# Graph attention layer with ELU, residual add and layer normalisation

A Trainium2 kernel in raw Bass, and a series of changes to it. Each change is traced through the code, then its result is given.

Sixteen graphs run in turn, fifteen in a `Fori` loop and the last unrolled, each in two passes over eight 128-row tiles. In the first pass the tensor engine transposes tiles of `x` and `adj` and multiplies by the split weights into four `acc` banks, while the scalar engine rounds each product into `wh_hi` and the vector engine forms `wh_lo`, the row scores and the edge counts. The second pass multiplies `adj_t` by `wh_lo` and `wh_hi` and, after `row_factors`, scales the rows, applies ELU, adds `x` and normalises, with gpsimd computing `rstd` and `shift`. The sync engine issues the loads and the scalar engine the stores. Order comes from semaphores whose counts rise through the whole run, including between dependent instructions of one engine.

## The reference

~~~python
import numpy as np
import jax
import jax.numpy as jnp
def _softmax(x, axis=-1):
    return jax.nn.softmax(x, axis=axis)
def _gelu(x):
    return jax.nn.gelu(x, approximate=True)
def _silu(x):
    return jax.nn.silu(x)
def _sigmoid(x):
    return jax.nn.sigmoid(x)
def _layernorm(x, axis=-1, eps=1e-5):
    m = jnp.mean(x, axis=axis, keepdims=True)
    v = jnp.var(x, axis=axis, keepdims=True)
    return (x - m) / jnp.sqrt(v + eps)
def _scatter_add(tgt, idx, src, axis=0):
    return tgt.at[idx].add(src)
def _segment_sum(src, seg, n):
    return jax.ops.segment_sum(src, seg, n)
kernel_name = 'mk_adj_resnorm_d1_adj_1024_8e1f95'
def setup_inputs(seed: int = 0):
    np.random.seed(seed)
    _w = jnp.asarray
    def _rec_inputs():
        import jax
        import jax.numpy as jnp
        _gk = jax.random.key(seed)
        x = -0.0002928 + 1 * jax.random.normal(jax.random.fold_in(_gk, 1), (16, 1024, 1024), jnp.float32)
        _a = jax.random.bernoulli(jax.random.fold_in(_gk, 2), 0.03125, (16, 1024, 1024))
        _a = jnp.logical_or(_a, jnp.swapaxes(_a, -1, -2))
        _a = jnp.logical_or(_a, jnp.eye(1024, dtype=bool))
        adj = _a.astype(jnp.int32)
        return x, adj
    x, adj = _rec_inputs()
    def _L0_gnn_setup():
        import jax, jax.numpy as jnp
        import numpy as np
        NEG_INF = -9000000000000000.0
        ALPHA = 0.2
        H, F = (16, 64)
        key = jax.random.key(seed)
        k1, k2, k3, k4, k5 = jax.random.split(key, 5)
        B, N, D = (8, 512, 1024)
        h = jax.random.normal(k1, (B, N, D), dtype=jnp.float32)
        adj = jax.random.randint(k2, (B, N, N), 0, 2, dtype=jnp.int32)
        adj_weight = jax.random.uniform(k3, (B, N, N), dtype=jnp.float32)
        W = jax.random.normal(k4, (1, D, D), dtype=jnp.float32) * (1.414 * (6.0 / (2 * D)) ** 0.5)
        a = jax.random.normal(k5, (1, H, 2 * F, 1), dtype=jnp.float32) * 0.1
        return {'h': h, 'adj': adj, 'adj_weight': adj_weight, 'W': W, 'a': a}
    _L0_gnn_all = _L0_gnn_setup()
    _L0_gnn_in = {k: v for k, v in _L0_gnn_all.items() if k in ('W', 'a', )}
    del _L0_gnn_all
    return {
        "x": x,
        "adj": adj,
        "L0_gnn_W": _L0_gnn_in["W"],
        "L0_gnn_a": _L0_gnn_in["a"],
    }
def reference(x, adj, L0_gnn_W, L0_gnn_a):
    import jax
    import jax.numpy as jnp
    def _L0_gnn_ref(h, adj, adj_weight, W, a):
        import jax, jax.numpy as jnp
        import numpy as np
        NEG_INF = -9000000000000000.0
        ALPHA = 0.2
        H, F = (16, 64)
        B, N, D = h.shape
        Wh = jnp.matmul(h, W)
        Wh = Wh.reshape(B, N, H, F).transpose(0, 2, 1, 3)
        Wh1 = jnp.matmul(Wh, a[:, :, :F, :])
        Wh2 = jnp.matmul(Wh, a[:, :, F:, :])
        e = jax.nn.leaky_relu(Wh1 + Wh2, negative_slope=ALPHA)
        mask = (adj == 0)[:, None, :, :]
        att = jnp.where(mask, NEG_INF, e)
        att = jax.nn.softmax(att, axis=-1)
        att = att * adj_weight[:, None, :, :]
        h_prime = jnp.matmul(att, Wh)
        h_prime = h_prime.transpose(0, 2, 1, 3).reshape(B, N, H * F)
        return jax.nn.elu(h_prime)
    x = _layernorm(x + _L0_gnn_ref(x, adj, adj, L0_gnn_W, L0_gnn_a), axis=-1)
    return x
_drawn_inputs = setup_inputs
def setup_inputs(seed=0):
    import zlib
    import numpy as np
    out = dict(_drawn_inputs(seed))
    spreads = {}
    factors = {}
    for name, (base, spread) in spreads.items():
        noise = np.random.default_rng([zlib.crc32(name.encode()), seed]).standard_normal(out[name].shape)
        drawn = base * np.exp(spread * noise) if base else spread * noise
        out[name] = jnp.asarray(drawn.astype(out[name].dtype))
    for name, factor in factors.items():
        out[name] = (out[name] * factor).astype(out[name].dtype)
    return out
~~~

## The kernel

This version passes the check below.

~~~python
from contextlib import ExitStack
import concourse.bass as bass
from concourse import mybir
F32 = mybir.dt.float32
F32R = mybir.dt.float32r
BF16 = mybir.dt.bfloat16
I32 = mybir.dt.int32
ALU = mybir.AluOpType
ACT = mybir.ActivationFunctionType
AX_X = mybir.AxisListType.X
P = 128
NEG_INF = -9000000000000000.0
LOWEST = -3.0e38
ALPHA = 0.2
EPS = 1e-5
def gat_resnorm_kernel(nc: bass.Bass, x: bass.AP, adj: bass.AP, w: bass.AP, a: bass.AP, out: bass.AP):
    B, N, D = x.shape
    H = a.shape[1]
    F = D // H
    TILES = N // P
    CHUNKS = D // P
    HALF = 512
    HALVES = D // HALF
    HH = H // HALVES
    BANKS = 4
    UNITS = 2 * TILES * HALVES
    SECOND = TILES * HALVES
    assert N == D and UNITS % BANKS == 0 and TILES == 8 and HALVES == 2
    with ExitStack() as ctx:
        def sb(name, shape, dt):
            return ctx.enter_context(nc.sbuf_tensor(name, shape, dt))
        def ps(name, shape, dt):
            return ctx.enter_context(nc.psum_tensor(name, shape, dt))
        def sem(name):
            return ctx.enter_context(nc.semaphore(name))
        w_hi = sb("w_hi", [P, CHUNKS, D], F32R)
        w_lo = sb("w_lo", [P, CHUNKS, D], F32R)
        wh_hi = sb("wh_hi", [P, TILES, D], F32R)
        wh_lo = sb("wh_lo", [P, TILES, D], F32R)
        adj_t = sb("adj_t", [P, TILES, N], F32R)
        xt_hi = sb("xt_hi", [P, 2, D], F32R)
        xt_lo = sb("xt_lo", [P, 2, D], F32R)
        x_in = sb("x_in", [P, 2, D], F32)
        adj_in = sb("adj_in", [P, N], F32)
        work = sb("work", [P, 3, D], F32)
        h_new = work[:, 0, :]
        rows = work[:, 1:3, :]
        a_sum = sb("a_sum", [P, D], F32)
        scrap = sb("scrap", [P, D], BF16)
        count_scrap = sb("count_scrap", [P, N], BF16)
        ident = sb("ident", [P, P], F32)
        score = sb("score", [P, TILES, H], F32)
        count = sb("count", [P, TILES], F32)
        absent = sb("absent", [P, TILES], F32)
        any_edge = sb("any_edge", [P, TILES], F32)
        all_edges = sb("all_edges", [P, TILES], F32)
        top = sb("top", [P, TILES, H], F32)
        below = sb("below", [P, 2, TILES, H], F32)
        weight = sb("weight", [P, 2, TILES, H], F32)
        total = sb("total", [P, TILES, H], F32)
        scale = sb("scale", [P, TILES, H], F32)
        row_sum = sb("row_sum", [P, 2], F32)
        neg_mean = sb("neg_mean", [P, 2], F32)
        sq_sum = sb("sq_sum", [P, 2], F32)
        variance = sb("variance", [P, 2], F32)
        rstd = sb("rstd", [P, 2], F32)
        shift = sb("shift", [P, 2], F32)
        per_feature = sb("per_feature", [P, 1], F32)
        eps = sb("eps", [P, 1], F32)
        minus_half = sb("minus_half", [P, 1], F32)
        acc = ps("acc", [P, BANKS, HALF], F32)
        xt_ps = ps("xt_ps", [P, CHUNKS, P], F32)
        adj_ps = ps("adj_ps", [P, TILES, P], F32)
        w_loaded = [sem(f"w_loaded{s}") for s in range(3)]
        w_split = sem("w_split")
        a_loaded = sem("a_loaded")
        a_summed = sem("a_summed")
        w_rounded = sem("w_rounded")
        zeroed = sem("zeroed")
        consts_ready = sem("consts_ready")
        x_loaded = [sem(f"x_loaded{s}") for s in range(2)]
        x_turned = sem("x_turned")
        xt_rounded = sem("xt_rounded")
        xt_split = sem("xt_split")
        adj_loaded = sem("adj_loaded")
        adj_cast = sem("adj_cast")
        adj_turned = sem("adj_turned")
        adj_t_ready = sem("adj_t_ready")
        adj_counted = sem("adj_counted")
        product_done = sem("product_done")
        bank_free = sem("bank_free")
        wh_rounded = sem("wh_rounded")
        wh_split = sem("wh_split")
        scored = sem("scored")
        exp_ready = sem("exp_ready")
        x_used = sem("x_used")
        relu_added = sem("relu_added")
        row_summed = sem("row_summed")
        mean_ready = sem("mean_ready")
        squares_ready = sem("squares_ready")
        below_ready = sem("below_ready")
        weight_ready = sem("weight_ready")
        dve_step = sem("dve_step")
        pool_step = sem("pool_step")
        act_step = sem("act_step")
        rstd_ready = sem("rstd_ready")
        normed = sem("normed")
        stored = [sem(f"stored{s}") for s in range(2)]
        x_rows = x.rearrange("b n d -> (b n) d")
        adj_rows = adj.rearrange("b n d -> (b n) d")
        out_rows = out.rearrange("b n d -> (b n) d")
        w_rows = w.rearrange("o k n -> (o k) n")
        a_row = a.rearrange("o h f l -> (o l) (h f)")
        block = ctx.enter_context(nc.Block())
        @block.sync
        def _(sp):
            def load_x(b, t, slot):
                sp.dma_start(x_in[:, slot, :], x_rows[bass.ds(b * N + t * P, P), :]).then_inc(x_loaded[slot], 16)
            def load_adj(b, t):
                sp.dma_start(adj_in[:, :].bitcast(I32), adj_rows[bass.ds(b * N + t * P, P), :])\
                  .then_inc(adj_loaded, 16)
            def load_w(c):
                sp.dma_start(work[:, c % 3, :], w_rows[c * P:(c + 1) * P, :]).then_inc(w_loaded[c % 3], 16)
            load_x(0, 0, 0)
            load_adj(0, 0)
            sp.dma_start(work[:, 1:3, :].rearrange("p t d -> p (t d)"),
                         a_row.to_broadcast([P, 2 * D])).then_inc(a_loaded, 16)
            load_w(0)
            sp.wait_ge(a_summed, 1)
            load_w(1)
            load_w(2)
            for c in range(3, CHUNKS):
                sp.wait_ge(w_split, c - 2)
                load_w(c)
            def graph(b, last):
                for t in range(TILES - 1):
                    if t != 1:
                        sp.wait_ge(x_turned, 8 * b + max(t, 1))
                    load_x(b, t + 1, t % 2)
                    sp.wait_ge(adj_turned, 8 * b + t + 1)
                    sp.wait_ge(adj_counted, 8 * b + t + 1)
                    load_adj(b, t + 1)
                if not last:
                    sp.wait_ge(adj_turned, 8 * b + TILES)
                    sp.wait_ge(adj_counted, 8 * b + TILES)
                    load_adj(b + 1, 0)
                for i in range(TILES - 1):
                    if i < 2:
                        sp.wait_ge(x_turned, 8 * b + TILES - 1 + i)
                    else:
                        sp.wait_ge(x_used, 8 * b + i - 1)
                    load_x(b, i, (i + 1) % 2)
                if not last:
                    sp.wait_ge(x_used, 8 * b + TILES - 2)
                    load_x(b + 1, 0, 0)
                sp.wait_ge(x_used, 8 * b + TILES - 1)
                load_x(b, TILES - 1, 1)
            with sp.Fori(0, B - 1) as b:
                graph(b, False)
            graph(B - 1, True)
        @block.tensor
        def _(pe):
            def turn_x(g, slot, loads, first=False):
                pe.wait_ge(x_loaded[slot], 16 * loads)
                if not first:
                    pe.wait_ge(xt_split, g)
                for c in range(CHUNKS):
                    last = nc.tensor.transpose(xt_ps[:, c, :], x_in[:, slot, c * P:(c + 1) * P], ident[:, :])
                last.then_inc(x_turned, 1)
            def turn_adj(b, t):
                pe.wait_ge(adj_cast, 8 * b + t + 1)
                if t:
                    pe.wait_ge(adj_t_ready, 8 * b + t)
                for j in range(TILES):
                    last = nc.tensor.transpose(adj_ps[:, j, :], adj_in[:, j * P:(j + 1) * P], ident[:, :])
                last.then_inc(adj_turned, 1)
            def make_wh(b, t, h):
                if True:
                    u = t * HALVES + h
                    cols = slice(h * HALF, (h + 1) * HALF)
                    pe.wait_ge(bank_free, UNITS * b + u + 1)
                    pe.wait_ge(xt_split, 8 * b + t + 1)
                    for c in range(CHUNKS):
                        if u == 0:
                            pe.wait_ge(w_split, c + 1)
                        hi = xt_hi[:, t % 2, c * P:(c + 1) * P]
                        lo = xt_lo[:, t % 2, c * P:(c + 1) * P]
                        bank = acc[:, u % BANKS, :]
                        nc.tensor.matmul(bank, lo, w_hi[:, c, cols], start=(c == 0), stop=False)
                        nc.tensor.matmul(bank, hi, w_lo[:, c, cols], start=False, stop=False)
                        last = nc.tensor.matmul(bank, hi, w_hi[:, c, cols], start=False, stop=(c == CHUNKS - 1))
                    last.then_inc(product_done, 1)
            def gather(b, i):
                pe.wait_ge(adj_t_ready, 8 * b + i + 1)
                for h in range(HALVES):
                    u = SECOND + i * HALVES + h
                    cols = slice(h * HALF, (h + 1) * HALF)
                    pe.wait_ge(bank_free, UNITS * b + u + 1)
                    for j in range(TILES):
                        if i == 0:
                            pe.wait_ge(wh_split, SECOND * b + j * HALVES + h + 1)
                        edges = adj_t[:, i, j * P:(j + 1) * P]
                        bank = acc[:, u % BANKS, :]
                        nc.tensor.matmul(bank, edges, wh_lo[:, j, cols], start=(j == 0), stop=False)
                        last = nc.tensor.matmul(bank, edges, wh_hi[:, j, cols], start=False, stop=(j == TILES - 1))
                    last.then_inc(product_done, 1)
            def graph(b, last):
                for t in range(TILES):
                    make_wh(b, t, 0)
                    if t < TILES - 1:
                        turn_x(8 * b + t + 1, t % 2, 8 * b + t // 2 + (2 if t % 2 == 0 else 1))
                    turn_adj(b, t)
                    make_wh(b, t, 1)
                for i in range(TILES):
                    if i == TILES - 1 and not last:
                        turn_x(8 * b + TILES, 0, 8 * b + 9)
                    gather(b, i)
            pe.wait_ge(consts_ready, 1)
            turn_x(0, 0, 1, first=True)
            with pe.Fori(0, B - 1) as b:
                graph(b, False)
            graph(B - 1, True)
        @block.scalar
        def _(act):
            def cast_adj(g):
                act.wait_ge(adj_loaded, 16 * (g + 1))
                nc.scalar.activation(adj_in[:, :], adj_in[:, :].bitcast(I32), ACT.Copy).then_inc(adj_cast, 1)
            def round_xt(g, slot):
                act.wait_ge(x_turned, g + 1)
                nc.scalar.activation(xt_hi[:, slot, :], xt_ps[:, :, :].rearrange("p c q -> p (c q)"), ACT.Copy)\
                    .then_inc(xt_rounded, 1)
            def round_wh(b, t, h):
                u = t * HALVES + h
                act.wait_ge(product_done, UNITS * b + u + 1)
                nc.scalar.activation(wh_hi[:, t, h * HALF:(h + 1) * HALF], acc[:, u % BANKS, :], ACT.Copy)\
                    .then_inc(wh_rounded, 1)
            def norm_squares(b, i):
                act.wait_ge(mean_ready, 8 * b + i + 1)
                nc.scalar.activation(scrap[:, :], rows[:, i % 2, :], ACT.Square, bias=neg_mean[:, i % 2:i % 2 + 1],
                                     accum_out=sq_sum[:, i % 2:i % 2 + 1]).then_inc(squares_ready, 1)
            def norm_store(b, i):
                s = i % 2
                act.wait_ge(rstd_ready, 8 * b + i + 1)
                nc.scalar.activation(rows[:, s, :], rows[:, s, :], ACT.Identity, bias=shift[:, s:s + 1],
                                     scale=rstd[:, s:s + 1]).then_inc(normed, 1)
                act.wait_ge(normed, 8 * b + i + 1)
                act.dma_start(out_rows[bass.ds(b * N + i * P, P), :], rows[:, s, :]).then_inc(stored[s], 16)
            def exp_neg_part(b, i, h):
                s = i % 2
                k = 16 * b + 2 * i + h
                part = rows[:, s, h * HALF:(h + 1) * HALF]
                act.wait_ge(bank_free, UNITS * b + SECOND + 2 * i + h + 1 + BANKS)
                nc.scalar.activation(part, h_new[:, h * HALF:(h + 1) * HALF], ACT.Relu, scale=-1.0)\
                    .then_inc(act_step, 1)
                act.wait_ge(act_step, k + 1)
                nc.scalar.activation(part, part, ACT.Exp, scale=-1.0).then_inc(exp_ready, 1)
            def graph(b, last):
                for t in range(TILES):
                    round_wh(b, t, 0)
                    if t < TILES - 1:
                        round_xt(8 * b + t + 1, (t + 1) % 2)
                    act.wait_ge(adj_turned, 8 * b + t + 1)
                    nc.scalar.activation(adj_t[:, t, :], adj_ps[:, :, :].rearrange("p j q -> p (j q)"), ACT.Copy)\
                        .then_inc(adj_t_ready, 1)
                    if t < TILES - 1 or not last:
                        cast_adj(8 * b + t + 1)
                    round_wh(b, t, 1)
                act.wait_ge(below_ready, b + 1)
                nc.scalar.activation(weight[:, :, :, :], below[:, :, :, :], ACT.Exp).then_inc(weight_ready, 1)
                for i in range(TILES):
                    if i == TILES - 1 and not last:
                        round_xt(8 * b + TILES, 0)
                    act.wait_ge(stored[i % 2], 64 * b + 16 * (i // 2) + 16)
                    exp_neg_part(b, i, 0)
                    if i:
                        norm_squares(b, i - 1)
                    exp_neg_part(b, i, 1)
                    if i:
                        norm_store(b, i - 1)
                norm_squares(b, TILES - 1)
                norm_store(b, TILES - 1)
            cast_adj(0)
            round_xt(0, 0)
            for c in range(CHUNKS):
                act.wait_ge(w_loaded[c % 3], 16 * (c // 3 + 1))
                nc.scalar.activation(w_hi[:, c, :], work[:, c % 3, :], ACT.Copy).then_inc(w_rounded, 1)
            act.wait_ge(w_split, CHUNKS)
            with act.Fori(0, B - 1) as b:
                graph(b, False)
            graph(B - 1, True)
            for s in range(2):
                act.wait_ge(stored[s], 16 * (B * TILES // 2 + 1))
        @block.vector
        def _(dve):
            def split_xt(g, slot):
                dve.wait_ge(xt_rounded, g + 1)
                nc.vector.tensor_tensor(xt_lo[:, slot, :], xt_ps[:, :, :].rearrange("p c q -> p (c q)"),
                                        xt_hi[:, slot, :].bitcast(F32), ALU.subtract).then_inc(xt_split, 1)
            def count_edges(b, t):
                dve.wait_ge(adj_cast, 8 * b + t + 1)
                if t:
                    dve.wait_ge(adj_counted, 8 * b + t)
                nc.vector.tensor_scalar(count_scrap[:, :], adj_in[:, :], 0.0, None, ALU.not_equal, ALU.add,
                                        accum_out=count[:, t:t + 1]).then_inc(adj_counted, 1)
            def split_wh(b, t, h):
                u = t * HALVES + h
                cols = slice(h * HALF, (h + 1) * HALF)
                bank = acc[:, u % BANKS, :]
                dve.wait_ge(wh_rounded, SECOND * b + u + 1)
                nc.vector.tensor_tensor(wh_lo[:, t, cols], bank, wh_hi[:, t, cols].bitcast(F32), ALU.subtract)\
                    .then_inc(wh_split, 1)
                nc.vector.tensor_tensor(h_new[:, cols], bank, a_sum[:, cols], ALU.mult).then_inc(bank_free, 1)
            def score_wh(b, t, h):
                u = t * HALVES + h
                dve.wait_ge(bank_free, UNITS * b + u + 1 + BANKS)
                nc.vector.tensor_reduce(score[:, t, h * HH:(h + 1) * HH],
                                        h_new[:, h * HALF:(h + 1) * HALF].rearrange("p (h f) -> p h f", f=F),
                                        AX_X, ALU.add).then_inc(scored, 1)
            STEPS = 16
            def row_factors(b):
                done = [0]
                def step(ins):
                    done[0] += 1
                    ins.then_inc(dve_step, 1)
                    dve.wait_ge(dve_step, STEPS * b + done[0])
                def per_head(v):
                    return v[:, :].unsqueeze(2).to_broadcast([P, TILES, H])
                e_part, n_part = below[:, 0, :, :], below[:, 1, :, :]
                p, q = weight[:, 0, :, :], weight[:, 1, :, :]
                dve.wait_ge(scored, SECOND * (b + 1))
                dve.wait_ge(adj_counted, 8 * (b + 1))
                step(nc.vector.scalar_tensor_tensor(out=score[:, :, :], in0=score[:, :, :], scalar=ALPHA,
                                                    in1=score[:, :, :], op0=ALU.mult, op1=ALU.max))
                step(nc.vector.tensor_scalar(any_edge[:, :], count[:, :], 0.0, None, ALU.is_gt))
                step(nc.vector.tensor_scalar(all_edges[:, :], count[:, :], float(N), None, ALU.is_ge))
                step(nc.vector.tensor_scalar(absent[:, :], count[:, :], -1.0, float(N), ALU.mult, ALU.add))
                step(nc.vector.tensor_tensor(score[:, :, :], score[:, :, :], per_head(any_edge), ALU.mult))
                step(nc.vector.tensor_scalar(any_edge[:, :], any_edge[:, :], -NEG_INF, NEG_INF, ALU.mult, ALU.add))
                step(nc.vector.tensor_tensor(score[:, :, :], score[:, :, :], per_head(any_edge), ALU.add))
                step(nc.vector.tensor_scalar(all_edges[:, :], all_edges[:, :], LOWEST, NEG_INF, ALU.mult, ALU.add))
                step(nc.vector.tensor_tensor(top[:, :, :], score[:, :, :], per_head(all_edges), ALU.max))
                step(nc.vector.tensor_tensor(e_part, score[:, :, :], top[:, :, :], ALU.subtract))
                step(nc.vector.tensor_scalar(n_part, top[:, :, :], -1.0, NEG_INF, ALU.mult, ALU.add))
                nc.vector.tensor_scalar(n_part, n_part, 0.0, None, ALU.min).then_inc(below_ready, 1)
                dve.wait_ge(weight_ready, b + 1)
                step(nc.vector.tensor_tensor(total[:, :, :], p, per_head(count), ALU.mult))
                step(nc.vector.tensor_tensor(q, q, per_head(absent), ALU.mult))
                step(nc.vector.tensor_tensor(total[:, :, :], total[:, :, :], q, ALU.add))
                step(nc.vector.reciprocal(total[:, :, :], total[:, :, :]))
                nc.vector.tensor_tensor(scale[:, :, :], p, total[:, :, :], ALU.mult).then_inc(dve_step, 1)
                dve.wait_ge(dve_step, STEPS * b + done[0] + 1)
                assert done[0] + 1 == STEPS
            nc.vector.memset(per_feature[:, :], 1.0 / D).then_inc(stored[0], 16)
            nc.vector.memset(eps[:, :], EPS).then_inc(stored[1], 16)
            nc.vector.memset(minus_half[:, :], -0.5).then_inc(bank_free, BANKS)
            dve.wait_ge(a_loaded, 16)
            pair = work[:, 1:3, :].rearrange("p t (h s f) -> p (t h) s f", s=2, f=F)
            nc.vector.tensor_tensor(a_sum[:, :].rearrange("p (h f) -> p h f", f=F), pair[:, :, 0, :],
                                    pair[:, :, 1, :], ALU.add).then_inc(a_summed, 1)
            split_xt(0, 0)
            for c in range(CHUNKS):
                dve.wait_ge(w_rounded, c + 1)
                nc.vector.tensor_tensor(w_lo[:, c, :], work[:, c % 3, :], w_hi[:, c, :].bitcast(F32),
                                        ALU.subtract).then_inc(w_split, 1)
            dve.wait_ge(w_split, CHUNKS)
            def graph(b, last):
                for t in range(TILES):
                    split_wh(b, t, 0)
                    score_wh(b, t, 0)
                    if t < TILES - 1:
                        split_xt(8 * b + t + 1, (t + 1) % 2)
                    count_edges(b, t)
                    split_wh(b, t, 1)
                    score_wh(b, t, 1)
                row_factors(b)
                for i in range(TILES):
                    s = i % 2
                    if i == TILES - 1 and not last:
                        split_xt(8 * b + TILES, 0)
                    for h in range(HALVES):
                        u = SECOND + i * HALVES + h
                        dve.wait_ge(product_done, UNITS * b + u + 1)
                        nc.vector.tensor_tensor(
                            h_new[:, h * HALF:(h + 1) * HALF].rearrange("p (h f) -> p h f", f=F),
                            acc[:, u % BANKS, :].rearrange("p (h f) -> p h f", f=F),
                            scale[:, i, h * HH:(h + 1) * HH].unsqueeze(2).to_broadcast([P, HH, F]),
                            ALU.mult).then_inc(bank_free, 1)
                    n = TILES - 1 + i if i < TILES - 1 else 2 * TILES - 1
                    slot = n % 2
                    loads = 8 * b + n // 2 + (2 if n % 2 == 0 else 1)
                    dve.wait_ge(bank_free, UNITS * b + SECOND + 2 * i + 2 + BANKS)
                    dve.wait_ge(x_loaded[slot], 16 * loads)
                    nc.vector.scalar_tensor_tensor(out=x_in[:, slot, :], in0=h_new, scalar=0.0,
                                                   in1=x_in[:, slot, :], op0=ALU.max, op1=ALU.add)\
                        .then_inc(relu_added, 1)
                    dve.wait_ge(relu_added, 8 * b + i + 1)
                    dve.wait_ge(exp_ready, 16 * b + 2 * i + 2)
                    nc.vector.scalar_tensor_tensor(out=rows[:, s, :], in0=rows[:, s, :], scalar=-1.0,
                                                   in1=x_in[:, slot, :], op0=ALU.add, op1=ALU.add,
                                                   accum_out=row_sum[:, s:s + 1]).then_inc(x_used, 1)
                    dve.wait_ge(x_used, 8 * b + i + 1)
                    nc.vector.tensor_scalar(neg_mean[:, s:s + 1], row_sum[:, s:s + 1], -1.0 / D, None, ALU.mult)\
                        .then_inc(mean_ready, 1)
            with dve.Fori(0, B - 1) as b:
                graph(b, False)
            graph(B - 1, True)
        @block.gpsimd
        def _(pool):
            nc.gpsimd.memset(ident[:, :], 0.0).then_inc(zeroed, 1)
            pool.wait_ge(zeroed, 1)
            nc.gpsimd.affine_select(out=ident[:, :], in_=ident[:, :], compare_op=ALU.not_equal, fill=1.0,
                                    base=0, pattern=[[-1, P]], channel_multiplier=1).then_inc(consts_ready, 1)
            pool.wait_ge(bank_free, BANKS)
            def tile(g, s):
                one = slice(s, s + 1)
                pool.wait_ge(squares_ready, g + 1)
                nc.gpsimd.tensor_tensor(variance[:, one], sq_sum[:, one], per_feature[:, :], ALU.mult)\
                    .then_inc(pool_step, 1)
                pool.wait_ge(pool_step, 3 * g + 1)
                nc.gpsimd.tensor_tensor(variance[:, one], variance[:, one], eps[:, :], ALU.add)\
                    .then_inc(pool_step, 1)
                pool.wait_ge(pool_step, 3 * g + 2)
                nc.gpsimd.tensor_tensor(rstd[:, one], variance[:, one], minus_half[:, :], ALU.pow)\
                    .then_inc(pool_step, 1)
                pool.wait_ge(pool_step, 3 * g + 3)
                nc.gpsimd.tensor_tensor(shift[:, one], neg_mean[:, one], rstd[:, one], ALU.mult)\
                    .then_inc(rstd_ready, 1)
            with pool.Fori(0, B * TILES, 2) as g:
                tile(g, 0)
                tile(g + 1, 1)
def kernel(x, adj, L0_gnn_W, L0_gnn_a):
    import numpy as _np
    import concourse.bacc as _bacc
    from concourse import mybir as _mybir
    from concourse.bass_utils import run_bass_kernel_spmd as _run
    nc = _bacc.Bacc("TRN2", target_bir_lowering=False, num_devices=1, dynamic_dma_scratch_size=4096)
    arrays, args = {}, []
    for name, value in (("x", x), ("adj", adj), ("W", L0_gnn_W), ("a", L0_gnn_a)):
        v = _np.ascontiguousarray(value)
        arrays[f"in_{name}"] = v
        args.append(nc.dram_tensor(f"in_{name}", v.shape, _mybir.dt.from_np(v.dtype), kind="ExternalInput").ap())
    args.append(nc.dram_tensor("out", arrays["in_x"].shape, _mybir.dt.float32, kind="ExternalOutput").ap())
    gat_resnorm_kernel(nc, *args)
    r = _run(nc, [arrays], core_ids=[0])
    return r.results[0]["out"]
~~~

## The check

Each version is built for the chip and then run in the instruction-level simulator with its race detector on. The run must end, and the outputs must be finite and agree with the reference within bounds. A version can fail by a data race (a PSUM bank conflict among them), a semaphore race, a deadlock, NaN or inf, wrong values, a read of memory that it has not written, or a refusal by the build. The simulator fills memory that was never written with NaN and refuses most reads of bytes that still belong to an earlier tile.

## Change 1, to the kernel above

~~~diff
--- before.py
+++ after.py
@@ -160,22 +160,20 @@
             graph(B - 1, True)
         @block.tensor
         def _(pe):
-            def turn_x(g, slot, loads, first=False):
+            def turn_x(g, slot, loads):
                 pe.wait_ge(x_loaded[slot], 16 * loads)
-                if not first:
-                    pe.wait_ge(xt_split, g)
+                pe.wait_ge(xt_split, g)
                 for c in range(CHUNKS):
                     last = nc.tensor.transpose(xt_ps[:, c, :], x_in[:, slot, c * P:(c + 1) * P], ident[:, :])
                 last.then_inc(x_turned, 1)
-            def turn_adj(b, t):
-                pe.wait_ge(adj_cast, 8 * b + t + 1)
-                if t:
-                    pe.wait_ge(adj_t_ready, 8 * b + t)
+            def turn_adj(g):
+                pe.wait_ge(adj_cast, g + 1)
+                pe.wait_ge(adj_t_ready, g)
                 for j in range(TILES):
                     last = nc.tensor.transpose(adj_ps[:, j, :], adj_in[:, j * P:(j + 1) * P], ident[:, :])
                 last.then_inc(adj_turned, 1)
-            def make_wh(b, t, h):
-                if True:
+            def make_wh(b, t):
+                for h in range(HALVES):
                     u = t * HALVES + h
                     cols = slice(h * HALF, (h + 1) * HALF)
                     pe.wait_ge(bank_free, UNITS * b + u + 1)
@@ -206,17 +204,16 @@
                     last.then_inc(product_done, 1)
             def graph(b, last):
                 for t in range(TILES):
-                    make_wh(b, t, 0)
                     if t < TILES - 1:
                         turn_x(8 * b + t + 1, t % 2, 8 * b + t // 2 + (2 if t % 2 == 0 else 1))
-                    turn_adj(b, t)
-                    make_wh(b, t, 1)
+                    turn_adj(8 * b + t)
+                    make_wh(b, t)
                 for i in range(TILES):
                     if i == TILES - 1 and not last:
                         turn_x(8 * b + TILES, 0, 8 * b + 9)
                     gather(b, i)
             pe.wait_ge(consts_ready, 1)
-            turn_x(0, 0, 1, first=True)
+            turn_x(0, 0, 1)
             with pe.Fori(0, B - 1) as b:
                 graph(b, False)
             graph(B - 1, True)
@@ -229,11 +226,6 @@
                 act.wait_ge(x_turned, g + 1)
                 nc.scalar.activation(xt_hi[:, slot, :], xt_ps[:, :, :].rearrange("p c q -> p (c q)"), ACT.Copy)\
                     .then_inc(xt_rounded, 1)
-            def round_wh(b, t, h):
-                u = t * HALVES + h
-                act.wait_ge(product_done, UNITS * b + u + 1)
-                nc.scalar.activation(wh_hi[:, t, h * HALF:(h + 1) * HALF], acc[:, u % BANKS, :], ACT.Copy)\
-                    .then_inc(wh_rounded, 1)
             def norm_squares(b, i):
                 act.wait_ge(mean_ready, 8 * b + i + 1)
                 nc.scalar.activation(scrap[:, :], rows[:, i % 2, :], ACT.Square, bias=neg_mean[:, i % 2:i % 2 + 1],
@@ -256,7 +248,6 @@
                 nc.scalar.activation(part, part, ACT.Exp, scale=-1.0).then_inc(exp_ready, 1)
             def graph(b, last):
                 for t in range(TILES):
-                    round_wh(b, t, 0)
                     if t < TILES - 1:
                         round_xt(8 * b + t + 1, (t + 1) % 2)
                     act.wait_ge(adj_turned, 8 * b + t + 1)
@@ -264,13 +255,17 @@
                         .then_inc(adj_t_ready, 1)
                     if t < TILES - 1 or not last:
                         cast_adj(8 * b + t + 1)
-                    round_wh(b, t, 1)
+                    for h in range(HALVES):
+                        u = t * HALVES + h
+                        act.wait_ge(product_done, UNITS * b + u + 1)
+                        nc.scalar.activation(wh_hi[:, t, h * HALF:(h + 1) * HALF], acc[:, u % BANKS, :], ACT.Copy)\
+                            .then_inc(wh_rounded, 1)
                 act.wait_ge(below_ready, b + 1)
                 nc.scalar.activation(weight[:, :, :, :], below[:, :, :, :], ACT.Exp).then_inc(weight_ready, 1)
                 for i in range(TILES):
                     if i == TILES - 1 and not last:
                         round_xt(8 * b + TILES, 0)
-                    act.wait_ge(stored[i % 2], 64 * b + 16 * (i // 2) + 16)
+                    act.wait_ge(stored[i % 2], 64 * b + 16 * (i // 2))
                     exp_neg_part(b, i, 0)
                     if i:
                         norm_squares(b, i - 1)
@@ -289,7 +284,7 @@
                 graph(b, False)
             graph(B - 1, True)
             for s in range(2):
-                act.wait_ge(stored[s], 16 * (B * TILES // 2 + 1))
+                act.wait_ge(stored[s], 16 * B * TILES // 2)
         @block.vector
         def _(dve):
             def split_xt(g, slot):
@@ -298,8 +293,7 @@
                                         xt_hi[:, slot, :].bitcast(F32), ALU.subtract).then_inc(xt_split, 1)
             def count_edges(b, t):
                 dve.wait_ge(adj_cast, 8 * b + t + 1)
-                if t:
-                    dve.wait_ge(adj_counted, 8 * b + t)
+                dve.wait_ge(adj_counted, 8 * b + t)
                 nc.vector.tensor_scalar(count_scrap[:, :], adj_in[:, :], 0.0, None, ALU.not_equal, ALU.add,
                                         accum_out=count[:, t:t + 1]).then_inc(adj_counted, 1)
             def split_wh(b, t, h):
@@ -350,8 +344,8 @@
                 nc.vector.tensor_tensor(scale[:, :, :], p, total[:, :, :], ALU.mult).then_inc(dve_step, 1)
                 dve.wait_ge(dve_step, STEPS * b + done[0] + 1)
                 assert done[0] + 1 == STEPS
-            nc.vector.memset(per_feature[:, :], 1.0 / D).then_inc(stored[0], 16)
-            nc.vector.memset(eps[:, :], EPS).then_inc(stored[1], 16)
+            nc.vector.memset(per_feature[:, :], 1.0 / D)
+            nc.vector.memset(eps[:, :], EPS)
             nc.vector.memset(minus_half[:, :], -0.5).then_inc(bank_free, BANKS)
             dve.wait_ge(a_loaded, 16)
             pair = work[:, 1:3, :].rearrange("p t (h s f) -> p (t h) s f", s=2, f=F)
@@ -365,13 +359,12 @@
             dve.wait_ge(w_split, CHUNKS)
             def graph(b, last):
                 for t in range(TILES):
-                    split_wh(b, t, 0)
-                    score_wh(b, t, 0)
                     if t < TILES - 1:
                         split_xt(8 * b + t + 1, (t + 1) % 2)
                     count_edges(b, t)
-                    split_wh(b, t, 1)
-                    score_wh(b, t, 1)
+                    for h in range(HALVES):
+                        split_wh(b, t, h)
+                        score_wh(b, t, h)
                 row_factors(b)
                 for i in range(TILES):
                     s = i % 2
~~~

The change moves both `make_wh` halves, and their rounding, splitting and scoring, after each tile's transposes and edge count, and drops the opening increments of `stored`. Two things are to be checked: whether every wait in the new order is met by an increment that does not sit behind it, and whether `64 * b + 16 * (i // 2)` on `stored` covers the last store from that `rows` slot.

On the tensor engine, tile `t` now runs `turn_x`, `turn_adj`, `make_wh`. `turn_x` needs `xt_split` 8b+t+1 and `turn_adj` needs `adj_t_ready` 8b+t; both come from work ahead of tile `t` on the posting engine. Unit `u` needs `bank_free` 32b+u+1, which, after the opening 4, is the release of unit u-4, two tiles back. `cast_adj(8 * b + t + 1)` needs a load that waits for `adj_counted` 8b+t+1, and `count_edges(b, t)` stands ahead of that tile's `split_wh`. No awaited increment sits behind its wait. `round_xt` may refill an `xt_hi` slot, because its `turn_x` follows `make_wh(b, t - 1)` on the tensor engine.

Each `rows` slot has four stores per graph, 16 apiece. Before tile `i` reuses it, 4b+i//2 stores were issued, so `64 * b + 16 * (i // 2)` is their full total, with no memset contributing. The final 1024 is 64 stores.

The `per_feature` and `eps` memsets precede the `minus_half` memset on the vector engine's FIFO queue, and gpsimd awaits its `bank_free` increment.

Verdict: it passes the check.

Result: the version passed the check.

## Change 2, on top of change 1

~~~diff
--- before.py
+++ after.py
@@ -134,7 +134,9 @@
                 load_w(c)
             def graph(b, last):
                 for t in range(TILES - 1):
-                    if t != 1:
+                    if t == 1:
+                        sp.wait_ge(x_used, 8 * b)
+                    else:
                         sp.wait_ge(x_turned, 8 * b + max(t, 1))
                     load_x(b, t + 1, t % 2)
                     sp.wait_ge(adj_turned, 8 * b + t + 1)
@@ -293,8 +295,7 @@
                                         xt_hi[:, slot, :].bitcast(F32), ALU.subtract).then_inc(xt_split, 1)
             def count_edges(b, t):
                 dve.wait_ge(adj_cast, 8 * b + t + 1)
-                dve.wait_ge(adj_counted, 8 * b + t)
-                nc.vector.tensor_scalar(count_scrap[:, :], adj_in[:, :], 0.0, None, ALU.not_equal, ALU.add,
+                nc.vector.tensor_scalar(h_new, adj_in[:, :], 0.0, None, ALU.not_equal, ALU.add,
                                         accum_out=count[:, t:t + 1]).then_inc(adj_counted, 1)
             def split_wh(b, t, h):
                 u = t * HALVES + h
~~~

The change sends the elementwise output of `count_edges` to `h_new`, drops its wait on `adj_counted`, and adds an `x_used` wait to the x loads. Two things are to be checked: whether each `count_edges` write to `h_new` is ordered before the `split_wh` write that follows, last tile included, and whether `score_wh` has finished with `h_new` before the next `count_edges` overwrites it.

`count_edges(b, t)` writes all 1024 columns of `h_new`, and `split_wh(b, t, 0)` then writes 512 of them. Its wait on `wh_rounded` follows `cast_adj(8 * b + t + 1)` on the scalar engine, which needs a load issued after `adj_counted` 8b+t+1, so the pair is ordered. At `t == 7` of the last graph `if t < TILES - 1 or not last` skips that cast and the chain is gone. This fault lies at the end of the run; an earlier one is met first.

In tile 0 of graph 0, `score_wh(0, 0, 1)` waits for `bank_free` 6, the multiply of `split_wh(0, 0, 1)`, and reads columns 512 to 1023. Its own increment, `scored`, is awaited only in `row_factors`. Next come `split_xt`, waiting for `xt_rounded` 3, and `count_edges(0, 1)`, waiting for `adj_cast` 2. Of the vector engine's own work, `adj_cast` 2 follows `adj_counted` 1 and what precedes it; `xt_rounded` 3 follows `xt_split` 2 and, through the x load queued on the sync engine, that same count.

The vector engine has therefore proved completion only through that multiply when `count_edges(0, 1)` overwrites what the reduce reads: a write after an unawaited read.

Verdict: it fails with a data race.

Result: the version failed with a data race.

~~~text
RaceCondition: Single-core race (core 0)
WRITE(work) without proper synchronization with prior op READ(work) which is DVE instruction #21, but this WRITE is only synchronized with DVE instructions through #20.
Prior Instruction I-2847 : DVE TensorReduce wait:S[bank_free]>=R[DVE_tmp_2844] out=[dt.float32@score_set+8:[[128, 128], [1, 8]]] in=[dt.float32@work_set+512:[[3072, 128], [64, 8], [1, 64]]] op=AluOpType.add axis=AxisListType.X  update:S[scored]++1
[cut]
~~~

## Change 3, on top of change 1

~~~diff
--- before.py
+++ after.py
@@ -160,15 +160,17 @@
             graph(B - 1, True)
         @block.tensor
         def _(pe):
-            def turn_x(g, slot, loads):
+            def turn_x(g, slot, loads, first=False):
                 pe.wait_ge(x_loaded[slot], 16 * loads)
-                pe.wait_ge(xt_split, g)
+                if not first:
+                    pe.wait_ge(xt_split, g)
                 for c in range(CHUNKS):
                     last = nc.tensor.transpose(xt_ps[:, c, :], x_in[:, slot, c * P:(c + 1) * P], ident[:, :])
                 last.then_inc(x_turned, 1)
-            def turn_adj(g):
-                pe.wait_ge(adj_cast, g + 1)
-                pe.wait_ge(adj_t_ready, g)
+            def turn_adj(b, t):
+                pe.wait_ge(adj_cast, 8 * b + t + 1)
+                if t:
+                    pe.wait_ge(adj_t_ready, 8 * b + t)
                 for j in range(TILES):
                     last = nc.tensor.transpose(adj_ps[:, j, :], adj_in[:, j * P:(j + 1) * P], ident[:, :])
                 last.then_inc(adj_turned, 1)
@@ -206,14 +208,14 @@
                 for t in range(TILES):
                     if t < TILES - 1:
                         turn_x(8 * b + t + 1, t % 2, 8 * b + t // 2 + (2 if t % 2 == 0 else 1))
-                    turn_adj(8 * b + t)
+                    turn_adj(b, t)
                     make_wh(b, t)
                 for i in range(TILES):
                     if i == TILES - 1 and not last:
                         turn_x(8 * b + TILES, 0, 8 * b + 9)
                     gather(b, i)
             pe.wait_ge(consts_ready, 1)
-            turn_x(0, 0, 1)
+            turn_x(0, 0, 1, first=True)
             with pe.Fori(0, B - 1) as b:
                 graph(b, False)
             graph(B - 1, True)
@@ -293,7 +295,8 @@
                                         xt_hi[:, slot, :].bitcast(F32), ALU.subtract).then_inc(xt_split, 1)
             def count_edges(b, t):
                 dve.wait_ge(adj_cast, 8 * b + t + 1)
-                dve.wait_ge(adj_counted, 8 * b + t)
+                if t:
+                    dve.wait_ge(adj_counted, 8 * b + t)
                 nc.vector.tensor_scalar(count_scrap[:, :], adj_in[:, :], 0.0, None, ALU.not_equal, ALU.add,
                                         accum_out=count[:, t:t + 1]).then_inc(adj_counted, 1)
             def split_wh(b, t, h):
@@ -344,8 +347,8 @@
                 nc.vector.tensor_tensor(scale[:, :, :], p, total[:, :, :], ALU.mult).then_inc(dve_step, 1)
                 dve.wait_ge(dve_step, STEPS * b + done[0] + 1)
                 assert done[0] + 1 == STEPS
-            nc.vector.memset(per_feature[:, :], 1.0 / D)
-            nc.vector.memset(eps[:, :], EPS)
+            nc.vector.memset(per_feature[:, :], 1.0 / D).then_inc(stored[0], 16)
+            nc.vector.memset(eps[:, :], EPS).then_inc(stored[1], 16)
             nc.vector.memset(minus_half[:, :], -0.5).then_inc(bank_free, BANKS)
             dve.wait_ge(a_loaded, 16)
             pair = work[:, 1:3, :].rearrange("p t (h s f) -> p (t h) s f", s=2, f=F)
~~~

The change makes the second waits in `turn_x`, `turn_adj` and `count_edges` conditional again and lets two memsets add 16 to each `stored` semaphore. Two things are to be checked: whether the scalar engine's `stored` thresholds still imply that the earlier store from the same `rows` slot has landed, and whether `turn_adj` at `t == 0` finds `adj_ps` already copied out by the previous graph.

The memsets of `per_feature` and `eps` now put 16 on each `stored` semaphore before any graph starts. The scalar engine still waits for `64 * b + 16 * (i // 2)`. In graph 0, `norm_store(0, 0)` is issued during tile 1 and raises `stored[0]` from 16 to 32 when its DMA ends. Tile 2 reuses slot 0 after waiting for 16, which the memset alone supplies. The Relu of `exp_neg_part(0, 2, 0)` then writes columns 0 to 511 of `rows[:, 0, :]` while the store may still be reading them. Being issued from the same engine does not help: by the Trainium skill's page "DMA: Bandwidth & Descriptors", only the full completion count marks the transfer as done.

`turn_adj(b, 0)` loses its own wait but stays safe. The preceding graph's `gather` at `i == 7` already made the tensor engine wait for `adj_t_ready` 8b.

A second fault is the closing wait for 1024: each semaphore now ends at 1040, so each slot's last store is uncovered. The tile 2 overwrite comes long before it.

Verdict: it fails with a data race.

Result: the version failed with a data race.

~~~text
RaceCondition: Single-core race (core 0)
WRITE(work) without proper synchronization with prior op READ(work) that updates stored0 to 32, but this WRITE only waited on stored0 >= 0. The prior op is SDMA packets on HWDGE queue of Activation (qActDynamicHW) engines 0,1,2,3,4,5,6,7,8,9,10,11,12,13,14,15 (#0 on engine 0).
Prior Instruction I-2383 : ACT DMACopy out=[dt.float32@out_set:R[Activation_tmp_2381][[1024, 128], [1, 1024]], R64[Activation_bcreg1_lo:Activation_bcreg1_hi]] in=[dt.float32@work_set+1024:[[3072, 128], [1, 1024]], R64[Activation_bcreg1_lo:Activation_bcreg1_hi]] queue=qActDynamicHW mode=Copy oob_is_err=True cce_op=AluOpType.bypass single_packet=False ant_dge_precooked=True  update:S[stored0]+=16
[cut]
~~~

## Change 4, on top of change 1

~~~diff
--- before.py
+++ after.py
@@ -47,7 +47,6 @@
         rows = work[:, 1:3, :]
         a_sum = sb("a_sum", [P, D], F32)
         scrap = sb("scrap", [P, D], BF16)
-        count_scrap = sb("count_scrap", [P, N], BF16)
         ident = sb("ident", [P, P], F32)
         score = sb("score", [P, TILES, H], F32)
         count = sb("count", [P, TILES], F32)
@@ -65,8 +64,6 @@
         variance = sb("variance", [P, 2], F32)
         rstd = sb("rstd", [P, 2], F32)
         shift = sb("shift", [P, 2], F32)
-        per_feature = sb("per_feature", [P, 1], F32)
-        eps = sb("eps", [P, 1], F32)
         minus_half = sb("minus_half", [P, 1], F32)
         acc = ps("acc", [P, BANKS, HALF], F32)
         xt_ps = ps("xt_ps", [P, CHUNKS, P], F32)
@@ -134,7 +131,9 @@
                 load_w(c)
             def graph(b, last):
                 for t in range(TILES - 1):
-                    if t != 1:
+                    if t == 1:
+                        sp.wait_ge(x_used, 8 * b)
+                    else:
                         sp.wait_ge(x_turned, 8 * b + max(t, 1))
                     load_x(b, t + 1, t % 2)
                     sp.wait_ge(adj_turned, 8 * b + t + 1)
@@ -293,8 +292,7 @@
                                         xt_hi[:, slot, :].bitcast(F32), ALU.subtract).then_inc(xt_split, 1)
             def count_edges(b, t):
                 dve.wait_ge(adj_cast, 8 * b + t + 1)
-                dve.wait_ge(adj_counted, 8 * b + t)
-                nc.vector.tensor_scalar(count_scrap[:, :], adj_in[:, :], 0.0, None, ALU.not_equal, ALU.add,
+                nc.vector.tensor_scalar(h_new, adj_in[:, :], 0.0, None, ALU.not_equal, ALU.add,
                                         accum_out=count[:, t:t + 1]).then_inc(adj_counted, 1)
             def split_wh(b, t, h):
                 u = t * HALVES + h
@@ -303,6 +301,8 @@
                 dve.wait_ge(wh_rounded, SECOND * b + u + 1)
                 nc.vector.tensor_tensor(wh_lo[:, t, cols], bank, wh_hi[:, t, cols].bitcast(F32), ALU.subtract)\
                     .then_inc(wh_split, 1)
+                if u == 0:
+                    dve.wait_ge(adj_counted, 8 * b + 1)
                 nc.vector.tensor_tensor(h_new[:, cols], bank, a_sum[:, cols], ALU.mult).then_inc(bank_free, 1)
             def score_wh(b, t, h):
                 u = t * HALVES + h
@@ -344,8 +344,6 @@
                 nc.vector.tensor_tensor(scale[:, :, :], p, total[:, :, :], ALU.mult).then_inc(dve_step, 1)
                 dve.wait_ge(dve_step, STEPS * b + done[0] + 1)
                 assert done[0] + 1 == STEPS
-            nc.vector.memset(per_feature[:, :], 1.0 / D)
-            nc.vector.memset(eps[:, :], EPS)
             nc.vector.memset(minus_half[:, :], -0.5).then_inc(bank_free, BANKS)
             dve.wait_ge(a_loaded, 16)
             pair = work[:, 1:3, :].rearrange("p t (h s f) -> p (t h) s f", s=2, f=F)
@@ -361,6 +359,8 @@
                 for t in range(TILES):
                     if t < TILES - 1:
                         split_xt(8 * b + t + 1, (t + 1) % 2)
+                    if t:
+                        dve.wait_ge(scored, SECOND * b + 2 * t)
                     count_edges(b, t)
                     for h in range(HALVES):
                         split_wh(b, t, h)
@@ -407,15 +407,12 @@
             def tile(g, s):
                 one = slice(s, s + 1)
                 pool.wait_ge(squares_ready, g + 1)
-                nc.gpsimd.tensor_tensor(variance[:, one], sq_sum[:, one], per_feature[:, :], ALU.mult)\
+                nc.gpsimd.tensor_scalar(variance[:, one], sq_sum[:, one], 1.0 / D, EPS, ALU.mult, ALU.add)\
                     .then_inc(pool_step, 1)
-                pool.wait_ge(pool_step, 3 * g + 1)
-                nc.gpsimd.tensor_tensor(variance[:, one], variance[:, one], eps[:, :], ALU.add)\
-                    .then_inc(pool_step, 1)
-                pool.wait_ge(pool_step, 3 * g + 2)
+                pool.wait_ge(pool_step, 2 * g + 1)
                 nc.gpsimd.tensor_tensor(rstd[:, one], variance[:, one], minus_half[:, :], ALU.pow)\
                     .then_inc(pool_step, 1)
-                pool.wait_ge(pool_step, 3 * g + 3)
+                pool.wait_ge(pool_step, 2 * g + 2)
                 nc.gpsimd.tensor_tensor(shift[:, one], neg_mean[:, one], rstd[:, one], ALU.mult)\
                     .then_inc(rstd_ready, 1)
             with pool.Fori(0, B * TILES, 2) as g:
~~~

The change replaces `count_scrap` with `h_new`, adds waits on `x_used`, `scored` and `adj_counted`, and fuses the variance steps on gpsimd into one `tensor_scalar`. Two things are to be checked: whether every `count_edges` write to `h_new` is ordered before the next `split_wh` write, beyond `u == 0` too, and whether the `pool_step` thresholds match two increments per tile.

`count_edges(b, t)` writes columns 0 to 1023 of `h_new` and increments `adj_counted`. For unit 0 the new wait orders the multiply in `split_wh`. For later tiles `split_wh` waits only on `wh_rounded`, and its link to the count runs through `cast_adj(8 * b + t + 1)`, whose load waits for `adj_counted` 8b+t+1. At `b == 15`, `t == 7` the scalar engine skips that cast by `if t < TILES - 1 or not last`. The rounding there follows `adj_turned` 128 and `product_done`, and the matmuls follow `xt_split` and `bank_free`; none needs `adj_counted` 128. So the multiply of `split_wh(15, 7, 0)` writes columns 0 to 511 with no proof that the count's write is complete.

What breaks is the check's rule for one engine: the queue is FIFO, the `wh_lo` subtract lies between, and the Trainium skill's page "VectorE: DVE Perf Modes" reports staleness only for reads after writes.

`pool_step` gains two per tile, from `tensor_scalar` and the power, so thresholds `2 * g + 1` and `2 * g + 2` match. That place holds.

Verdict: it fails with a data race.

Result: the version failed with a data race.

~~~text
RaceCondition: Single-core race (core 0)
WRITE(work) without proper synchronization with prior op WRITE(work) which is DVE instruction #1883, but this WRITE is only synchronized with DVE instructions through #1882.
Prior Instruction I-3307 : DVE TensorScalarPtr wait:S[adj_cast]>=128 out=[dt.float32@work_set:[[3072, 128], [1, 1024]], dt.float32@count_set+7:[[8, 128], [1, 1]]] in=[dt.float32@adj_in_set:[[1024, 128], [1, 1024]], 0] op0=AluOpType.not_equal reverse0=False op1=AluOpType.add reverse1=False apply_transpose=False is_tensor_scalar_addr=False is_scalar_tensor_tensor=False is_tensor_tensor_scan=False negate_second_output=False  update:S[adj_counted]++1
[cut]
~~~

## Change 5, on top of change 1

~~~diff
--- before.py
+++ after.py
@@ -134,7 +134,9 @@
                 load_w(c)
             def graph(b, last):
                 for t in range(TILES - 1):
-                    if t != 1:
+                    if t == 1:
+                        sp.wait_ge(x_used, 8 * b)
+                    else:
                         sp.wait_ge(x_turned, 8 * b + max(t, 1))
                     load_x(b, t + 1, t % 2)
                     sp.wait_ge(adj_turned, 8 * b + t + 1)
@@ -303,6 +305,8 @@
                 dve.wait_ge(wh_rounded, SECOND * b + u + 1)
                 nc.vector.tensor_tensor(wh_lo[:, t, cols], bank, wh_hi[:, t, cols].bitcast(F32), ALU.subtract)\
                     .then_inc(wh_split, 1)
+                if u == 0:
+                    dve.wait_ge(adj_counted, 8 * b + 1)
                 nc.vector.tensor_tensor(h_new[:, cols], bank, a_sum[:, cols], ALU.mult).then_inc(bank_free, 1)
             def score_wh(b, t, h):
                 u = t * HALVES + h
~~~

The change adds a wait on `x_used` before the x load at `t == 1` and a wait on `adj_counted` in `split_wh` at `u == 0`. Two things are to be checked: whether `count_edges(b, 0)` precedes that `split_wh` on the vector engine, so `adj_counted` can reach `8 * b + 1`, and whether `x_used` can reach `8 * b` without any load queued behind its wait.

In the version it starts from, the vector engine's tile loop calls `count_edges(b, t)` before both `split_wh` halves. `count_edges(b, 0)` waits for `adj_cast` 8b+1, posted by a cast that precedes graph b's tile loop on the scalar engine, and for `adj_counted` 8b, posted by its own earlier calls. It then raises `adj_counted` to 8b+1. The wait at `u == 0` asks for that value, so its source stands ahead of it.

`x_used` gains 8 per graph, one per tile, so 8b is the last tile of the preceding graph; for graph 0 the threshold is 0. That tile needs its second-pass `x` in slot 1, with threshold 16 · 8b on `x_loaded[1]`. The load `load_x(b, TILES - 1, 1)` closes the preceding graph's queue, ahead of the new wait.

Just before, at `t == 0`, the sync engine awaits `adj_counted` 8b+1. `count_edges(b, 0)` follows that last `x_used` increment on the vector engine, so 8b is already reached. The load at `t == 1` refills slot 1 after its last reader.

Verdict: it passes the check.

Result: the version passed the check.
